# A change to a kernel

A Trainium2 kernel in raw Bass. Each change is traced through the code before it is run; then its result is given, and at the end why.

## The inputs

From the reference program:

~~~python
kernel_name = 'mk_decoder_postln_d2_seqx_r8_7ba2c5'
~~~

The reference program's inputs, by name, type and shape:

~~~text
x: float32 [4, 256, 128]
ctx_512: float32 [4, 1601, 64]
L0_attn_Wq: float32 [128, 128]
L0_attn_bq: float32 [128]
L0_attn_Wk: float32 [128, 128]
L0_attn_bk: float32 [128]
L0_attn_Wv: float32 [128, 128]
L0_attn_bv: float32 [128]
L0_attn_Wo: float32 [128, 128]
L0_attn_bo: float32 [128]
L0_xattn_Wk: float32 [128, 128]
L0_xattn_bk: float32 [128]
L0_xattn_Wq: float32 [128, 128]
L0_xattn_bq: float32 [128]
L0_xattn_Wv: float32 [128, 128]
L0_xattn_bv: float32 [128]
L0_xattn_Wck: float32 [64, 128]
L0_xattn_bck: float32 [128]
L0_xattn_Wcq: float32 [128, 128]
L0_xattn_bcq: float32 [128]
L0_xattn_Wcv: float32 [64, 128]
L0_xattn_bcv: float32 [128]
L0_xattn_Wp: float32 [128, 128]
L0_xattn_bp: float32 [128]
L0_ffn_Wg: float32 [8, 128]
L0_ffn_W1: float32 [8, 256, 128]
L0_ffn_b1: float32 [8, 256]
L0_ffn_W2: float32 [8, 256, 128]
L0_ffn_b2: float32 [8, 256]
L0_ffn_W3: float32 [8, 128, 256]
L0_ffn_b3: float32 [8, 128]
L1_attn_w_in: float32 [128, 256]
L1_attn_b_in: float32 [256]
L1_attn_w_gx: float32 [8, 32, 16]
L1_attn_b_gx: float32 [128]
L1_attn_w_ga: float32 [8, 32, 16]
L1_attn_b_ga: float32 [128]
L1_attn_a_real_param: float32 [128]
L1_attn_a_imag_param: float32 [128]
L1_attn_w_out: float32 [256, 128]
L1_attn_b_out: float32 [128]
L1_xattn_Wq: float32 [128, 128]
L1_xattn_bq: float32 [128]
L1_xattn_Wk: float32 [64, 128]
L1_xattn_bk: float32 [128]
L1_xattn_Wv: float32 [64, 128]
L1_xattn_bv: float32 [128]
L1_ffn_w1_w: float32 [512, 128]
L1_ffn_w1_s: float32 [512]
L1_ffn_w2_w: float32 [512, 128]
L1_ffn_w2_s: float32 [512]
L1_ffn_h1_w: float32 [512, 512]
L1_ffn_h1_s: float32 [512]
L1_ffn_h2_w: float32 [512, 512]
L1_ffn_h2_s: float32 [512]
L1_ffn_w3_w: float32 [128, 512]
L1_ffn_w3_s: float32 [128]
~~~

## The kernel

This version passes the check below. Parts that the changes do not touch are left out, as marked.

~~~python
from contextlib import ExitStack
import numpy as np
import concourse.bass as bass
from concourse import mybir
ALU = mybir.AluOpType
ACT = mybir.ActivationFunctionType
AX = mybir.AxisListType
F32 = mybir.dt.float32
BF16 = mybir.dt.bfloat16
F32R = mybir.dt.float32r
U32 = mybir.dt.uint32
NB, TQ, C = 4, 256, 128
T = NB * TQ
H, HD = 16, 8
TK, CC = 1601, 64
# ... lines 16 to 24 left out
E, DFF = 8, 256
HID = 512
CH = 512
NCH = T // CH
# ... lines 29 to 41 left out
EXP_LN = "natural_log_exp_and_others"
# ... lines 43 to 51 left out
def decoder_program(nc, a, out):
    persistent = ExitStack()
    with persistent:
        def keep(name, shape, dt=F32):
            return persistent.enter_context(nc.sbuf_tensor(name, shape, dt))
# ... lines 57 to 59 left out
        def sems(stack, *names):
            made = [sem_owner[0].enter_context(nc.semaphore(n)) for n in names]
            if sem_owner[0] is first_sems:
                first_named.extend(made)
            return made
        X = keep("X", [C, T])
        R = keep("R", [C, T])
# ... lines 67 to 69 left out
        col = {n: biases[:, i:i + 1] for i, n in enumerate(BIAS_COLUMNS)}
# ... lines 71 to 76 left out
        def ln_parts(stack, tag, psum_c, psum_v, r_ready, apart=False, buffers=None, first=0):
            sq, lnv, rstd = buffers or [stack.enter_context(nc.sbuf_tensor(f"{tag}_{n}", [C, T], F32)) for n in ("sq", "ln", "rstd")]
            centred, squared, var_ready, lnv_ready, rstd_ready, x_ready = sems(
# ... lines 80 to 109 left out
        later = {n: keep(f"w_{n}", a[n].shape) for n in ("wg", "iota")}
        slots_scope = ExitStack()
        persistent.enter_context(slots_scope)
        def slot(name, shape, dt):
            return slots_scope.enter_context(nc.sbuf_tensor(name, shape, dt))
# ... lines 115 to 121 left out
        def held(scope, name, shape, dt=F32):
            return scope.enter_context(nc.sbuf_tensor(name, shape, dt))
# ... lines 124 to 139 left out
        with ExitStack() as st:
# ... lines 141 to 166 left out
            ld_masks, later_in, raw_in, *parts_left = (persistent.enter_context(nc.semaphore(n)) for n in (
# ... lines 168 to 234 left out
            pe_ln, pe_ln2, act_ln, act_ln2, dve_ln, x_ready = ln_parts(st, "ln1", by_chunk[:, :, 0], by_chunk[:, :, 1], g_r,
                                                                       buffers=(qsq, *ln1_buffers))
# ... lines 237 to 255 left out
            with nc.Block() as block:
                @block.sync
                def _(sp):
# ... lines 259 to 281 left out
                    def load_split(kind, m):
# ... lines 283 to 285 left out
                        for e in range(2):
                            row = 16 * g + HD * e
                            dst = ks[s][head_rows(e)] if kind == "ks" else qq[s][head_rows(e), ("qc", "qs").index(kind)]
# ... lines 289 to 451 left out
                def _(pe):
# ... lines 453 to 639 left out
                    def half(h):
# ... lines 641 to 694 left out
                    def keep_clock(count):
                        constant = masks_b[:].rearrange("p i h n -> p (i h n)")
                        for i in range(count):
                            pe.matmul(ps[:, 0, :], constant[:, 0:128], constant[:, 0:512], start=True, stop=True)
# ... lines 699 to 723 left out
                def _(act):
# ... lines 725 to 731 left out
                    for c in range(NCH):
                        for i, (dst, bias) in enumerate(((qt, "bq0"), (kt, "bk0"))):
                            act.wait_ge(g_qk, 2 * c + i + 1)
                            act.activation(dst[:, c * CH:(c + 1) * CH], ps[:, 4 + 2 * c + i, :], ACT.Identity,
                                           bias=col[bias]).then_inc(g_qk_sb, 1)
                    def high(j):
# ... lines 738 to 743 left out
                        else:
                            act.activation(parts_of(j)[0], ps[:, j % 2, 0:w], ACT.Identity,
                                           bias=col[x_bias[kind]]).then_inc(j_hi, 1)
# ... lines 747 to 819 left out
                def _(dve):
# ... lines 821 to 827 left out
                    def own_values(c):
                        dve.wait_ge(g_v, c + 1)
                        dve.tensor_tensor(v0[:, 4 * c:4 * c + 4, 0:C], ps[:, 2 + c, :].rearrange("p (t n) -> p t n", t=4),
                                          bv0.unsqueeze(1).to_broadcast([128, 4, C]), ALU.add).then_inc(g_v_sb, 1)
# ... lines 832 to 834 left out
                    def rest(j):
# ... lines 836 to 844 left out
                        else:
                            dve.scalar_tensor_tensor(out=rem[:, j % 2, 0:w], in0=ps[:, j % 2, 0:w], scalar=col[x_bias[kind]],
                                                     in1=high, op0=ALU.add, op1=ALU.subtract).then_inc(j_rem, 1)
# ... lines 848 to 851 left out
                    def values(n):
                        dve.wait_ge(v_ps, n + 1)
                        if values_order[n][0] == "x":
                            b = values_order[n][1]
                            dve.tensor_tensor(vss[:, b], ps[:, 2 + n % 2, 0:2 * H * VW].rearrange(
                                "p (t g n) -> p g t n", t=2, g=NG), bv_x.rearrange("p (g n) -> p g n", g=NG).unsqueeze(
                                    2).to_broadcast([128, NG, 2, 4 * VW]), ALU.add).then_inc(v_sb, 1)
# ... lines 859 to 863 left out
                    def divide(b):
# ... lines 865 to 868 left out
                        dve.tensor_tensor(o_tok[:, 2 * b:2 * b + 2, :], o[:, :, 0:C],
                                          rden[:, 2 * b:2 * b + 2].unsqueeze(2).to_broadcast([128, 2, C]),
                                          ALU.mult).then_inc(g_otok, 1)
                    def residual(c):
                        dve.wait_ge(g_wo, c + 1)
                        dve.scalar_tensor_tensor(out=R[:, c * CH:(c + 1) * CH], in0=ps[:, 5 + 2 * c, :],
                                                 scalar=col["bo0"], in1=X[:, c * CH:(c + 1) * CH],
                                                 op0=ALU.add, op1=ALU.add).then_inc(g_r, 1)
# ... lines 877 to 910 left out
                    def reduce_half(m, i):
# ... lines 912 to 914 left out
                        if i < 12:
                            jt, c = i // 3, i % 3
                            dve.tensor_reduce(pm[:, m % 2, c, :, jt], banks, AX.X, ALU.max).then_inc(s1_read, 1)
                        elif i == 12:
                            dve.tensor_reduce(pm[:, m % 2, 3, :, :], banks[:, :, 0:4 * KLAST].rearrange("p e (i n) -> p e i n", i=4),
                                              AX.X, ALU.max).then_inc(s1_read, 1)
                        else:
                            t = i - 13
                            w = 128 * (t + 1)
                            dve.tensor_reduce(nm[:, :, 1, :].rearrange("p e (j t) -> p e j t", t=2)[:, :, :, t],
                                              banks[:, :, 0:2 * w].rearrange("p e (j n) -> p e j n", j=2),
                                              AX.X, ALU.max, negate=True).then_inc(s1_read, 1)
# ... lines 927 to 943 left out
                    def projected(c):
                        at = slice(c * CH, (c + 1) * CH)
                        dve.wait_ge(proj, c + 1)
                        dve.scalar_tensor_tensor(out=R[:, at], in0=ps[:, 4 + c, :], scalar=col["bp"], in1=X[:, at],
                                                 op0=ALU.add, op1=ALU.add).then_inc(b3_r, 1)
                    def last_normalise(n):
# ... lines 950 to 953 left out
                        dve.tensor_tensor(o, o, last_bc, ALU.mult).then_inc(last_scaled, 1)
                        dve.wait_ge(last_scaled, 2 * i + 2)
                        dve.tensor_tensor(o[:, 0:TQ], o[:, 0:TQ], o[:, TQ:2 * TQ], ALU.add).then_inc(last_ys, 1)
# ... lines 957 to 976 left out
        def right(name, shape, dt=F32):
            return persistent.enter_context(nc.sbuf_tensor(name, shape, dt, side="right"))
# ... lines 979 to 981 left out
        up_in, down_in = ([persistent.enter_context(nc.semaphore(f"{n}_in{s}")) for s in range(2)] for n in ("up", "down"))
        sem_owner[0] = persistent
        emit_rest(nc, a, out, keep, sems, first_sems, first_named, ln_parts, X, R, ctx_t, col, (outputs_scope, slots_scope), later,
                  (up_w, down_w, exp_bias, up_in, down_in, exp_scr), b3, comb_scr, ctx_scr)
def emit_rest(nc, a, out, keep, sems, first_sems, first_named, ln_parts, X, R, ctx_t, col, scopes, later, experts, b3,
# ... lines 987 to 995 left out
        for part in range(2):
            src = parts_of_all[part, bass.ds(e, 1), :, 2 * DFF:].rearrange("o p n -> (o p) n")
            sp.dma_start(down_w[s][part][:].bitcast(F32), src).then_inc(down_in[s], 16)
    for scope in scopes:
# ... lines 1000 to 1005 stand in the diff
    in_context = {n: over_context(ctx_t, 1 + i, F32) for i, n in enumerate(("h1w", "h2w"))}
# ... lines 1007 to 1012 stand in the diff
        idxf = sb("idxf", [128, 8, 8])
        w12 = sb("w12", [128, 8, 4])
        w2 = sb("w2", [128, 8, 1])
        c1 = sb("c1", [128, 8, E])
        c2 = sb("c2", [128, 8, E])
        comb = sb("comb", [128, 8, E])
        comb_t = sb("comb_t", [E, T])
        NF = DFF // 128
        comb_bc = [sb(f"comb_bc{s}", [128, T]) for s in range(2)]
        sg = sb("sg", [128, 2, CH])
        hv = sb("hv", [128, 2, CH])
        whole = sb("whole4", [128, 4, CH])
        hh = [sb(f"hh_{part}", [128, 4, CH], F32R) for part in ("high", "low")]
        xa = [sb(f"x4_{part}", [C, T], F32R) for part in ("high", "low")]
        ln_buffers = [sb(f"ln_{n}", [C, T]) for n in ("sq", "ln", "rstd")]
        ps = st.enter_context(nc.psum_tensor("ps4", [128, 8, 512], F32))
        (r_kept, gates, chain, expd, combs, comb_ps, comb_sb, first_ps, stored) = sems(
            st, "r_kept", "gates", "b3_chain", "expd", "combs", "comb_ps", "comb_sb", "first_ps", "stored")
        comb_in = sems(st, "comb_in0", "comb_in1")
        (x_high, x_low, full_done, high_done, later_in, gv_ready, sg_done, hv_done, h_done, w3_done, out_done, r_ready) = sems(
            st, "b4_x_high", "b4_x_low", "b4_full", "b4_high", "b4_later", "gv_ready", "sg_done", "hv_done", "h_done", "w3_done", "moe_out", "b4_r")
# ... lines 1034 to 1044 stand in the diff
                for s in range(2):
                    load_up(sp, s, s)
                    load_down(sp, s, s)
                def load_comb(e, s):
                    sp.dma_start(comb_bc[s][:], comb_scr[bass.ds(e, 1), :].to_broadcast([128, T])).then_inc(comb_in[s], 16)
# ... lines 1050 to 1053 left out
                with sp.Fori(1, E // 2) as i:
                    for s in range(2):
                        sp.wait_ge(gv_ready, i * (2 * NT) + (s - 1) * NT)
                        sp.wait_ge(full_done, i * (2 * NT) + (s - 1) * NT)
                        load_up(sp, i * 2 + s, s)
                        load_comb(i * 2 + s, s)
                        sp.wait_ge(w3_done, i * (2 * NT) + (H_FREE + (s - 1) * NT))
                        load_down(sp, i * 2 + s, s)
            @block.gpsimd
            def _(pool):
# ... lines 1064 to 1067 left out
                for n in LATER:
                    pool.dma_start(later[n][:], a[n]).then_inc(later_in, 16)
                pool.dma_start(ctx_2[:].bitcast(F32), ctx_scr.rearrange("part p b n -> (part p) b n")).then_inc(later_in, 16)
                for n, weight in in_context.items():
                    pool.dma_start(weight, a[n]).then_inc(later_in, 16)
                pool.wait_ge(later_in, 16 * (len(LATER) + 1 + len(in_context)))
            @block.tensor
            def _(pe):
                pe.sem_inc(w3_done, H_FREE)
                def route(c):
                    for t in range(4 * c, 4 * c + 4):
                        last = pe.matmul(GATES[:, t, :], X[:, t * 128:(t + 1) * 128], wg[:], start=True, stop=True)
                    last.then_inc(gates, 1)
# ... lines 1081 to 1083 left out
                def weights():
                    pe.wait_ge(combs, 1)
                    for c in range(NCH):
# ... lines 1087 to 1089 left out
                        last.then_inc(first_ps, 1)
# ... lines 1091 to 1094 left out
                def biases():
                    for c in range(NCH):
                        pe.wait_ge(comb_sb, c + 1)
                        pe.matmul(ps[:, 4 + c, :], b3[:], comb_t[:, c * CH:(c + 1) * CH], start=True, stop=False,
                                  skip_group_check=True)
                def passes(o, weight, x, start):
                    pe.matmul(o, weight[0], x[0], start=start, stop=False, skip_group_check=True)
# ... lines 1102 to 1108 stand in the diff
                    for m in range(2):
                        at = m * DFF + f * 128
                        last = passes(ps[:, 2 * m + k % 2, :], [w[:, at:at + 128] for w in up_w[s]],
# ... lines 1112 to 1118 stand in the diff
                    passes(ps[:, 4 + c, :], [w[:, f * 128:(f + 1) * 128] for w in down_w[s]], [h[:, k, :] for h in hh],
                           False).then_inc(w3_done, 1)
                def expert(i, s, before):
                    pe.wait_ge(up_in[s], i * 48 + 48)
                    for k in range(NT):
                        if before is None and k < NCH:
                            if k == 1:
                                pe.wait_ge(x2_ready, 1)
                                route(1)
                            pe.wait_ge(x_high, k + 1)
                            pe.wait_ge(x_low, k + 1)
                        up(i, s, k)
                        if before is None and k == NCH - 1:
                            weights()
                        if before is None and k == NT - 1:
                            biases()
                        if k == NT - 1:
                            down(i, s, 0)
                        elif before:
# ... lines 1138 to 1153 stand in the diff
                def x_part(c):
                    at = slice(c * CH, (c + 1) * CH)
                    act.activation(xa[0][:, at], X[:, at], ACT.Copy).then_inc(x_high, 1)
                x_part(0)
                act_ln2_c(1)
                act_ln2_v(1)
                act.wait_ge(x2_ready, 1)
                x_part(1)
                act.wait_ge(chain, DIFFERENCE)
# ... lines 1163 to 1169 stand in the diff
                                   bias=exp_bias[s][:, f:f + 1]).then_inc(sg_done, 1)
# ... lines 1171 to 1177 stand in the diff
                        gate(i, s, k)
                        if first and k == 1:
                            for c in range(NCH):
# ... lines 1181 to 1197 stand in the diff
                dve.sem_inc(hv_done, GV_FREE)
                def x_part(c):
                    at = slice(c * CH, (c + 1) * CH)
                    dve.wait_ge(x_high, c + 1)
                    dve.tensor_tensor(xa[1][:, at], X[:, at], xa[0][:, at], ALU.subtract).then_inc(x_low, 1)
# ... lines 1203 to 1205 left out
                def link(ins):
                    count[0] += 1
                    ins.then_inc(chain, 1)
                def linked(back=0):
                    dve.wait_ge(chain, count[0] - back)
                dve.wait_ge(gates, 2)
# ... lines 1212 to 1221 left out
                dve.wait_ge(expd, 1)
                link(dve.tensor_scalar(w12[:, :, 2:3], w12[:, :, 1:2], 1.0, None, ALU.add))
                linked(1)
                link(dve.tensor_tensor(c1[:], iota[:].rearrange("p (t e) -> p t e", t=8),
                                       idxf[:, :, 0:1].to_broadcast([128, 8, E]), ALU.is_equal))
                linked(1)
                link(dve.reciprocal(w12[:, :, 3:4], w12[:, :, 2:3]))
                link(dve.tensor_tensor(c2[:], iota[:].rearrange("p (t e) -> p t e", t=8),
                                       idxf[:, :, 1:2].to_broadcast([128, 8, E]), ALU.is_equal))
                linked(1)
                link(dve.tensor_tensor(w2[:], w12[:, :, 1:2], w12[:, :, 3:4], ALU.mult))
                link(dve.tensor_tensor(c1[:], c1[:], w12[:, :, 3:4].to_broadcast([128, 8, E]), ALU.mult))
                linked(1)
                link(dve.tensor_tensor(c2[:], c2[:], w2[:].to_broadcast([128, 8, E]), ALU.mult))
# ... lines 1236 to 1252 stand in the diff
                                      ALU.mult).then_inc(full_done, 1)
                def low_part(i, s, k):
                    dve.wait_ge(high_done, i * (2 * NT) + (s * NT + k + 1))
                    dve.tensor_tensor(hh[1][:, k, :], whole[:, k, :], hh[0][:, k, :],
                                      ALU.subtract).then_inc(h_done, 1)
# ... lines 1258 to 1260 left out
                for c in range(NCH):
# ... lines 1262 to 1264 left out
                for k in range(2):
                    scaled(0, 0, k)
                low_part(0, 0, 0)
                for k in range(2, NT):
# ... lines 1269 to 1290 stand in the diff
    with ExitStack() as st:
        def sb(name, shape, dt=F32):
# ... lines 1293 to 1299 stand in the diff
        prob = sb("prob6", [128, RING, 2, TQ])
        qk = sb("qk6", [2 * CC, 2, T], F32R)
        q = sb("q6", [C, T])
        total = sb("total6", [128, 2, 2, TQ])
        shift = sb("shift6", [128, 2, TQ])
        osb = sb("osb6", [128, 2, TQ])
        high_w, low_w = ({n: sb(f"{part}_{n}", a[n].shape, F32R) for n in FFN_WEIGHTS} for part in ("high", "low"))
        with ExitStack() as whole_scope:
            ffn_w = {n: whole_scope.enter_context(nc.sbuf_tensor(f"w_{n}", a[n].shape, F32))[:] for n in ("w12", "w3")}
        hidden_parts = [sb(f"hidden{i}", [128, NM, CH], F32R) for i in range(3)]
        ln_buffers = [sb(f"ln456_{n}", [C, T]) for n in ("sq", "ln", "rstd")]
# ... lines 1311 to 1322 stand in the diff
                                                                           buffers=ln_buffers)
        wq = later["wq6"]
        wk = later["wk6"]
        ones = later["ones6"]
        ctx_k = later["ctx_k"]
        wv, ident = later["wv6"], later["ident"]
        qk_high, qk_low = qk[:, 0, :], qk[:, 1, :]
        bkq = sb("bkq6", [128, 2 * NB])
        nm = sb("nm6", [128, 2 * NB])
        nm_b = sb("nm_b6", [128, 2 * NB])
        rden, att = (later["carry"][:, i * 2 * TQ:(i + 1) * 2 * TQ].rearrange("p (s q) -> p s q", s=2) for i in range(2))
        (q_ps, q_sb, qk_ps, qk_sb, s1_ready, s1_red, row_ps, row_sb, s2_ready, exp_done, av_done, o_sb, fin_ps,
         drec, added, att_done, r_ready, split, ffn_in, bkq_sb, nm_done, filled, qk_part, weight_high, bkq_ps) = sems(st, *[f"b6_{n}" for n in (
             "q_ps", "q_sb", "qk_ps", "qk_sb", "s1_ready", "s1_red", "row_ps", "row_sb", "s2_ready", "exp_done",
             "av_done", "o_sb", "fin_ps", "drec", "added", "att_done", "r", "split", "ffn_in", "bkq_sb", "nm_done", "filled", "qk_part", "weight_high", "bkq_ps")])
        pe_ln5, pe_ln5_v, act_ln5, act_ln5_v, dve_ln5, x5_ready = ln_parts(st, "ln5", s1[:, 0:2, :], s1[:, 2:4, :], r_ready,
                                                                   buffers=ln_buffers)
# ... lines 1340 to 1359 left out
        (x_split, full_done, high_done, g1_done, g2_done, up_ps, sg_done, ha_done, h1_ps, hb_done, h2_ps, hc_done, y_ps, r7_ready, stored) = sems(
            st, *[f"b7_{n}" for n in ("x_split", "full_done", "high_done", "g1_done", "g2_done", "up_ps", "sg_done", "ha_done", "h1_ps", "hb_done", "h2_ps", "hc_done", "y_ps",
                                      "r", "stored")])
        pe_ln, pe_ln2, act_ln, _, dve_ln, x_ready, act_log, act_exp = ln_parts(
            st, "ln6", ps[:, 4:6, :], ps[:, 6:8, :], r7_ready, apart=True, buffers=ln_buffers)
        tiles = [(c, m) for c in range(NCH) for m in range(NM)]
        with nc.Block() as block:
            @block.sync
            def _(sp):
                for c in range(NCH):
                    sp.wait_ge(x_ready, c + 1)
                    sp.dma_start(out[:, c * CH:(c + 1) * CH], X[:, c * CH:(c + 1) * CH]).then_inc(stored, 16)
                sp.wait_ge(stored, 16 * NCH)
            @block.gpsimd
            def _(pool):
                pool.wait_ge(states_ps, NCH)
                for n in ffn_w:
                    pool.dma_start(ffn_w[n], a[n]).then_inc(ffn_in, 16)
                pool.wait_ge(ffn_in, 16 * len(ffn_w))
                for k, (c, m) in enumerate(tiles):
                    pool.wait_ge(high_done, k + 1)
                    pool.tensor_tensor(ha[c][1][:, m, :], whole[:, k % 4, :], ha[c][0][:, m, :],
# ... lines 1382 to 1399 stand in the diff
                        pe.matmul(ps[:, 7, 0:3 * C], wgate[:, 0, 0, :], wgate_row, start=True, stop=True)
                pe.matmul(ps[:, 0, 0:C], later["wq6_t"][:], wk[:], start=True, stop=True)
                pe.matmul(ps[:, 0, C:C + 1], wk[:], col["bq6"], start=True, stop=True).then_inc(qk_w_ps, 1)
                def state_products(c, parts):
                    for i in parts:
                        pe.wait_ge(chain[c], PRODUCTS + i + 3)
                        last = pe.matmul(ps[:, 4 + c, :], wout[:, i // 2, :], v[("t1", "t2", "t5", "t6")[i]][:, c * CH:(c + 1) * CH],
                                         start=(i == 0), stop=(i == 3))
                        if i == 3:
                            last.then_inc(states_ps, 1)
                def query_products(c, bank):
                    pe.wait_ge(x4_ready, c + 1)
                    pe.matmul(ps[:, bank, :], qk_w[:, 0:C], X[:, c * CH:(c + 1) * CH], start=True, stop=True).then_inc(qk_ps, 1)
# ... lines 1413 to 1418 left out
                def queries(c, bank):
                    pe.matmul(ps[:, bank, :], wq[:], X[:, c * CH:(c + 1) * CH], start=True, stop=True).then_inc(q_ps, 1)
                def query_major(b, t):
                    n = 2 * b + t
                    if t == 0:
                        pe.wait_ge(qk_sb, 1 + b // (NB // NCH))
# ... lines 1425 to 1432 left out
                def max_row(b):
# ... lines 1434 to 1436 left out
                    if b == 1:
                        pe.wait_ge(bkq_sb, NCH)
# ... lines 1439 to 1456 left out
                def outputs(b, p):
                    k = b * PAIRS + p
                    pe.wait_ge(exp_done, k + 1)
                    for t in range(2 * p, min(2 * p + 2, NKT)):
                        m = 128 if t < NKT - 1 else KLAST
                        side = slice(CC * (t % 2), CC * (t % 2 + 1))
# ... lines 1463 to 1480 left out
                        done = passes(ps[:, UP[k % len(UP)][i], :], (high_w["w12"][:, i, :], low_w["w12"][:, i, :]), m,
                                      [part[c][:] for part in xa], True, True)
                    done.then_inc(up_ps, 1)
                pe.wait_ge(gate_sb, 2 * NCH)
# ... lines 1485 to 1507 stand in the diff
                for b in range(NB):
                    for p in range(PAIRS):
                        if p + 1 < PAIRS:
                            scores_t(b, p + 1)
# ... lines 1512 to 1517 left out
                        if b == 0 and p == 3:
                            pe.wait_ge(qk_sb, NCH)
# ... lines 1520 to 1563 left out
                for c in range(NCH):
# ... lines 1565 to 1567 left out
                                      [part[:, i, :] for part in hc[c]], i == 0, i == NM - 1)
                    done.then_inc(y_ps, 1)
                pe_ln(0)
                pe_ln(1)
                pe_ln2(0)
# ... lines 1573 to 1596 stand in the diff
                    act.activation(v["nrm"][:, s], v["ga"][:, s], ACT.Exp, scale=sp_[:, 6:7]).then_inc(mags, 1)
                    act.activation(v["mag"][:, s], v["ga"][:, s], ACT.Exp, scale=sp_[:, 5:6]).then_inc(mags, 1)
                for c in range(NCH):
                    s = slice(c * CH, (c + 1) * CH)
                    act.wait_ge(nrm_in, 2 * c + 2)
                    act.activation(v["nrm"][:, s], v["nrm"][:, s], ACT.Sqrt).then_inc(nrm_out, 1)
                act.preload_act_table(ACT.Sin)
                for c in range(NCH):
                    s = slice(c * CH, (c + 1) * CH)
# ... lines 1606 to 1616 stand in the diff
                act.activation(qk_w[:], ps[:, 0, 0:C + 1], ACT.Copy).then_inc(qk_w_sb, 1)
                act_ln4(0)
                act_ln4_v(0)
                def queries(c, bank):
                    act.wait_ge(q_ps, c + 1)
                    act.activation(q[:, c * CH:(c + 1) * CH], ps[:, bank, :], ACT.Identity, bias=col["bq6"]).then_inc(q_sb, 1)
# ... lines 1623 to 1627 left out
                def shifts(k):
# ... lines 1629 to 1631 left out
                    if k < 2:
                        act.wait_ge(*((qk_sb, 1), (r4_ready, NCH))[k])
# ... lines 1634 to 1639 left out
                for b in range(NB):
                    for p in range(PAIRS):
# ... lines 1642 to 1648 left out
                        act.activation(prob[0:m, k % RING].rearrange("p i q -> p (i q)")[:, 0:w], s2[0:m, k % 2, 0:w],
                                       ACT.Exp).then_inc(exp_done, 1)
# ... lines 1651 to 1668 left out
                for k, (c, m) in enumerate(tiles):
# ... lines 1670 to 1672 left out
                    act.activation(sg[:, k % 2, :], ps[:, UP[k % len(UP)][0], :], ACT.Silu, scale=col[f"s1_{m}"]).then_inc(sg_done, 1)
# ... lines 1674 to 1679 left out
                def gelus(scale, banks, ready, done, read, read_before):
                    for k, (c, m) in enumerate(tiles):
# ... lines 1682 to 1686 left out
                        act.activation(whole[:, k % 4, :], ps[:, banks[k % 2], :], ACT.Gelu,
                                       scale=col[f"{scale}_{m}"]).then_inc(done, 1)
# ... lines 1689 to 1692 left out
                act.preload_act_table_set("natural_log")
                act_ln(0)
                act_ln(1)
                act_log(0)
                act_log(1)
                act.preload_act_table_set(EXP_LN)
                act_exp(0)
# ... lines 1700 to 1712 stand in the diff
                    count[c] += 1
                def last_step(c):
                    dve.wait_ge(chain[c], count[c])
                def before_last(c):
# ... lines 1717 to 1723 stand in the diff
                    last_step(c)
                    step(c, dve.tensor_tensor(w["t1"], w["tau"], w["tk"], ALU.subtract))
                    last_step(c)
                    step(c, dve.tensor_scalar(w["thi"], w["t1"], ROUND12, ROUND12, ALU.add, ALU.subtract))
                    last_step(c)
                    step(c, dve.tensor_tensor(w["tlo"], w["t1"], w["thi"], ALU.subtract))
                    before_last(c)
                    step(c, dve.tensor_tensor_scan(w["chi"], w["carry"], w["thi"], 0.0, ALU.mult, ALU.add))
                    before_last(c)
                    step(c, dve.tensor_tensor_scan(w["clo"], w["carry"], w["tlo"], 0.0, ALU.mult, ALU.add))
                    before_last(c)
                    step(c, dve.tensor_scalar(w["tk"], w["chi"], ROUND, ROUND, ALU.add, ALU.subtract))
# ... lines 1736 to 1738 left out
                    step(c, dve.tensor_tensor(w["tau"], w["t1"], w["clo"], ALU.add))
                    assert count[c] == THETA
                def norms(c):
                    w = by_chunk[c]
                    dve.wait_ge(mags, 2 * c + 2)
                    dve.memset(w["mag"][:, ::TQ], 0.0)
                    dve.tensor_scalar(w["t2"], w["nrm"], -1.0, 1.0, ALU.mult, ALU.add).then_inc(nrm_in, 1)
                    dve.wait_ge(nrm_in, 2 * c + 1)
                    dve.tensor_scalar(w["nrm"], w["t2"], 1e-6, None, ALU.max).then_inc(nrm_in, 1)
                def inputs(c):
                    w = by_chunk[c]
                    dve.wait_ge(nrm_out, c + 1)
                    step(c, dve.tensor_tensor(w["gx"], w["nrm"], w["gx"], ALU.mult))
                    last_step(c)
                    step(c, dve.tensor_tensor(w["xre"], w["xre"], w["gx"], ALU.mult))
                    step(c, dve.tensor_tensor(w["xim"], w["xim"], w["gx"], ALU.mult))
                    assert count[c] == INPUTS
                def states(c):
                    w = by_chunk[c]
                    dve.wait_ge(trig, 3 * c + 3)
                    step(c, dve.scalar_tensor_tensor(out=w["sn"], in0=w["s"], scalar=2.0, in1=w["c"], op0=ALU.mult, op1=ALU.mult))
# ... lines 1760 to 1775 left out
                    dve.tensor_tensor_scan(w["xre"], w["mag"], w["t1"], 0.0, ALU.mult, ALU.add).then_inc(chain[c], 1)
# ... lines 1777 to 1779 left out
                    dve.tensor_tensor_scan(w["xim"], w["mag"], w["t3"], 0.0, ALU.mult, ALU.add).then_inc(chain[c], 1)
# ... lines 1781 to 1793 left out
                def output(c):
                    dve.wait_ge(states_ps, c + 1)
                    dve.scalar_tensor_tensor(out=R[:, c * CH:(c + 1) * CH], in0=ps[:, 4 + c, :], scalar=col["b_out"],
                                             in1=X[:, c * CH:(c + 1) * CH], op0=ALU.add, op1=ALU.add).then_inc(r4_ready, 1)
                def split_x(c):
                    at = slice(c * CH, (c + 1) * CH)
                    dve.wait_ge(x5_ready, c + 1)
                    dve.tensor_copy(xa[0][c][:], X[:, at]).then_inc(x_split, 1)
                    dve.wait_ge(x_split, 2 * c + 1)
                    dve.tensor_tensor(xa[1][c][:], X[:, at], xa[0][c][:], ALU.subtract).then_inc(x_split, 1)
                def split_qk(c, bank):
                    at = slice(c * CH, (c + 1) * CH)
                    dve.wait_ge(qk_ps, c + 1)
                    dve.tensor_scalar(qk_high[:, at], ps[:, bank, :], qk_w[:, C:C + 1], None, ALU.add).then_inc(qk_part, 1)
                    dve.wait_ge(qk_part, c + 1)
                    dve.scalar_tensor_tensor(out=qk_low[:, at], in0=ps[:, bank, :], scalar=qk_w[:, C:C + 1], in1=qk_high[:, at],
                                             op0=ALU.add, op1=ALU.subtract).then_inc(qk_sb, 1)
                def add(b, p):
                    k = b * PAIRS + p
                    dve.wait_ge(exp_done, k + 1)
                    if p == 1:
                        if b >= 2:
                            dve.wait_ge(fin_ps, b - 1)
                        dve.tensor_tensor(total[:, b % 2], prob[:, (k - 1) % RING], prob[:, k % RING], ALU.add).then_inc(added, 1)
                    elif p:
                        dve.wait_ge(added, (PAIRS - 1) * b + p - 1)
                        rows, sides = (slice(0, 128), slice(0, 2)) if p < PAIRS - 1 else (slice(0, KLAST), slice(0, 1))
                        dve.tensor_tensor(total[rows, b % 2, sides], total[rows, b % 2, sides], prob[rows, k % RING, sides],
                                          ALU.add).then_inc(added, 1)
# ... lines 1823 to 1825 left out
                def maxima(b, tiles):
# ... lines 1827 to 1833 left out
                    if t:
                        dve.wait_ge(bkq_sb, 1 + b // (NB // NCH))
# ... lines 1836 to 1859 left out
                for b in range(NB):
# ... lines 1861 to 1882 left out
                    dve.tensor_tensor(att[:, b % 2, :], fin[:, 0:TQ], rden[:, b % 2, :], ALU.mult).then_inc(att_done, 1)
# ... lines 1884 to 1887 left out
                    if b % 2:
                        last.then_inc(r_ready, 1)
# ... lines 1890 to 1921 left out
LATER = ("win", "wgate", "wout", "carry", "wq6", "wq6_t", "wk6", "wv6", "ones6", "ctx_k")
FFN_WEIGHTS = ("w12", "h1w", "h2w", "w3")
BIAS_COLUMNS = ("bq0", "bk0", "bo0", "bks", "bqs", "bqc", "bp", "eps", "a_real", "one", "b_in0", "b_in1", "bgx", "bga",
                "half_pi", "a_imag", "b_out", "bq6", "bk6", "bv6", *[f"{n}_{m}" for n in ("s1", "s2", "sh1", "sh2") for m in range(4)], "s3")
def laid_out(i):
# ... lines 1927 to 1945 left out
    def value_bias(name):
        bias = value_columns(f[name][None])
# ... lines 1948 to 1976 left out
    gates = np.zeros((2, 2 * C, C), f4)
# ... lines 1978 to 2017 left out
~~~

## The check

Each version is built for the chip and then run in the instruction-level simulator with its race detector on. The run must end, and the outputs must be finite and agree with the reference within bounds. A version can fail by a data race, a semaphore race, a deadlock, NaN or inf, wrong values, a read of memory that it has not written, or a refusal by the build. The simulator fills memory that was never written with NaN and refuses most reads of bytes that still belong to an earlier tile. The race detector takes semaphore waits and drains, with what follows from them, as order. Queue order serves between TensorE's matmuls and transposes, except in the row-tile case below; on another engine it does not order a compute instruction's write after an earlier compute instruction's read, whatever the distance. It also counts as data races, when nothing orders them, two engines on one PSUM bank and 32-partition quadrant, reads included; two matmuls from different row tiles of one tiling mode into one bank and quadrant; and two Pool instructions in which different Q7 cores both read or both write the same 16 partitions, the cores being counted from each operand's start partition. A wait on an engine's compute instruction covers its earlier compute instructions. Most reads of SBUF or PSUM bytes last written under another tensor's name are refused, padding included.

## Change 1, to the kernel above

~~~diff
--- before.py
+++ after.py
@@ -1000,6 +1000,7 @@
         scope.close()
     later.update({n: keep(f"w_{n}", a[n].shape) for n in LATER})
     ctx_2 = keep("ctx_2", [2 * CC, NB, TKE], F32R)
+    sp_ = keep("sp_", [C, 8])
     NM = HID // 128
     def over_context(tensor, n, dt):
         return tensor[:].bitcast(dt).rearrange("p b k -> p (b k)")[:, n * NM * CH:(n + 1) * NM * CH].rearrange("p (m n) -> p m n", m=NM)
@@ -1007,6 +1008,7 @@
     with ExitStack() as st:
         def sb(name, shape, dt=F32):
             return st.enter_context(nc.sbuf_tensor(name, shape, dt))
+        x_first = {n: sb(f"{n}_first", [C, T]) for n in ("xre", "xim")}
         wg, ident, iota = (later[n] for n in ("wg", "ident", "iota"))
         top = sb("top", [128, 8, 8])
         idx = sb("idx", [128, 8, 8], U32)
@@ -1034,11 +1036,14 @@
         pe_ln2_c, pe_ln2_v, act_ln2_c, act_ln2_v, dve_ln2, x2_ready = ln_parts(
             st, "ln2", ps[:, 4:6, :], ps[:, 6:8, :], r_kept, buffers=ln_buffers, first=1)
         pe_ln, pe_ln2, act_ln, act_ln2, dve_ln, x_ready = ln_parts(
-            st, "ln3", ps[:, 0:2, :], ps[:, 2:4, :], r_ready, buffers=ln_buffers)
+            st, "ln3", ps[:, 6:8, :], ps[:, 4:6, :], r_ready, buffers=ln_buffers)
         GV_FREE, H_FREE = 2, 4
         GATES, FIRST, TURNED = ps[:, 6, 0:8 * E].rearrange("p (t e) -> p t e", t=8), ps[:, 6:8, :], ps[0:E, 4:6, :]
         tiles = [(f, c) for f in range(NF) for c in range(NCH)]
+        chunk_tiles = [(f, c) for c in range(NCH) for f in range(NF)]
         NT = len(tiles)
+        def tile(i, s, k):
+            return (chunk_tiles if isinstance(i, int) and i == E // 2 - 1 and s == 1 else tiles)[k]
         with nc.Block() as block:
             @block.sync
             def _(sp):
@@ -1102,7 +1107,7 @@
                     pe.matmul(o, weight[0], x[1], start=False, stop=False, skip_group_check=True)
                     return pe.matmul(o, weight[1], x[0], start=False, stop=True, skip_group_check=True)
                 def up(i, s, k):
-                    f, c = tiles[k]
+                    f, c = tile(i, s, k)
                     done = i * (2 * NT) + (s * NT + k + 1)
                     pe.wait_ge(sg_done, done)
                     pe.wait_ge(hv_done, done)
@@ -1112,7 +1117,7 @@
                                       [x[:, c * CH:(c + 1) * CH] for x in xa], True)
                     last.then_inc(gv_ready, 1)
                 def down(i, s, k):
-                    f, c = tiles[k]
+                    f, c = tile(i, s, k)
                     pe.wait_ge(h_done, i * (2 * NT) + (s * NT + k + 1))
                     if k == 0:
                         pe.wait_ge(down_in[s], i * 32 + 32)
@@ -1138,16 +1143,23 @@
                             down(*before, k + 1)
                 expert(0, 0, None)
                 expert(0, 1, (0, 0))
-                with pe.Fori(1, E // 2) as i:
+                with pe.Fori(1, E // 2 - 1) as i:
                     expert(i, 0, (i - 1, 1))
                     expert(i, 1, (i, 0))
-                for k in range(1, NT):
-                    down(E // 2 - 1, 1, k)
-                pe.wait_ge(r_ready, 2)
+                last = E // 2 - 1
+                expert(last, 0, (last - 1, 1))
+                expert(last, 1, (last, 0))
+                for k in range(1, NT - 1):
+                    down(last, 1, k)
                 pe_ln(0)
+                down(last, 1, NT - 1)
+                pe_ln2(0)
                 pe_ln(1)
-                pe_ln2(0)
                 pe_ln2(1)
+                pe.wait_ge(later_in, 16 * (len(LATER) + 1 + len(in_context)))
+                pe.wait_ge(x_ready, 1)
+                for i in range(2):
+                    pe.matmul(ps[:, i, :], later["win"][:, i, :], X[:, 0:CH], start=True, stop=True).then_inc(first_ps, 1)
             @block.scalar
             def _(act):
                 act.sem_inc(sg_done, GV_FREE)
@@ -1163,7 +1175,7 @@
                 act.activation(w12[:, :, 1:2], w12[:, :, 0:1], ACT.Exp).then_inc(expd, 1)
                 act.preload_act_table(ACT.Silu)
                 def gate(i, s, k):
-                    f = tiles[k][0]
+                    f = tile(i, s, k)[0]
                     act.wait_ge(gv_ready, i * (2 * NT) + (s * NT + k + 1))
                     act.wait_ge(hv_done, i * (2 * NT) + (s * NT + k + 1))
                     act.activation(sg[:, k % 2, :], ps[:, k % 2, :], ACT.Silu,
@@ -1171,7 +1183,7 @@
                 def high_part(i, s, k):
                     act.wait_ge(full_done, i * (2 * NT) + (s * NT + k + 1))
                     act.activation(hh[0][:, k, :], whole[:, k, :], ACT.Copy).then_inc(high_done, 1)
-                def expert(i, s, first=False):
+                def expert(i, s, first=False, last=False):
                     act.wait_ge(up_in[s], i * 48 + 48)
                     gate(i, s, 0)
                     for k in range(1, NT):
@@ -1181,17 +1193,28 @@
                                 act.wait_ge(first_ps, c + 1)
                                 act.activation(comb_bc[0][:, c * CH:(c + 1) * CH], FIRST[:, c, :], ACT.Copy).then_inc(comb_in[0], 8)
                         high_part(i, s, k - 1)
+                    if last:
+                        act.preload_act_table_set(EXP_LN)
                     high_part(i, s, NT - 1)
                 expert(0, 0, True)
                 expert(0, 1)
-                with act.Fori(1, E // 2) as i:
+                with act.Fori(1, E // 2 - 1) as i:
                     for s in range(2):
                         expert(i, s)
-                act.preload_act_table_set(EXP_LN)
+                for s in range(2):
+                    expert(E // 2 - 1, s, last=s == 1)
+                act.activation(sp_[:, 0:1], col["a_real"], ACT.Abs).then_inc(expd, 1)
+                act.wait_ge(expd, 2)
+                act.activation(sp_[:, 1:2], sp_[:, 0:1], ACT.Exp, scale=-1.0).then_inc(expd, 1)
+                act.wait_ge(expd, 3)
+                act.activation(sp_[:, 2:3], sp_[:, 1:2], ACT.Ln, bias=col["one"]).then_inc(expd, 1)
                 act_ln(0)
+                act_ln2(0)
                 act_ln(1)
-                act_ln2(0)
                 act_ln2(1)
+                for i, (n, b) in enumerate((("xre", "b_in0"), ("xim", "b_in1"))):
+                    act.wait_ge(first_ps, NCH + i + 1)
+                    act.activation(x_first[n][:, 0:CH], ps[:, i, :], ACT.Identity, bias=col[b])
             @block.vector
             def _(dve):
                 dve.sem_inc(r_kept, NCH)
@@ -1236,17 +1259,17 @@
                 linked()
                 dve.tensor_tensor(comb[:], c1[:], c2[:], ALU.add).then_inc(combs, 1)
                 def weighted(i, s, k):
-                    f, c = tiles[k]
+                    f, c = tile(i, s, k)
                     gated(i, s, k)
                     scaled(i, s, k)
                 def gated(i, s, k):
-                    f, c = tiles[k]
+                    f, c = tile(i, s, k)
                     dve.wait_ge(sg_done, i * (2 * NT) + (GV_FREE + s * NT + k + 1))
                     dve.scalar_tensor_tensor(out=hv[:, k % 2, :], in0=ps[:, 2 + k % 2, :],
                                              scalar=exp_bias[s][:, NF + f:NF + f + 1],
                                              in1=sg[:, k % 2, :], op0=ALU.add, op1=ALU.mult).then_inc(hv_done, 1)
                 def scaled(i, s, k):
-                    f, c = tiles[k]
+                    f, c = tile(i, s, k)
                     dve.wait_ge(hv_done, i * (2 * NT) + (GV_FREE + s * NT + k + 1))
                     dve.wait_ge(w3_done, i * (2 * NT) + (s * NT + k + 1))
                     dve.tensor_tensor(whole[:, k, :], hv[:, k % 2, :], comb_bc[s][:, c * CH:(c + 1) * CH],
@@ -1269,22 +1292,34 @@
                     weighted(0, 0, k)
                     low_part(0, 0, k - 1)
                 low_part(0, 0, NT - 1)
-                def expert(i, s):
+                def expert(i, s, last=False):
                     dve.wait_ge(comb_in[s], i * 16 + 16)
                     dve.wait_ge(up_in[s], i * 48 + 48)
                     weighted(i, s, 0)
                     for k in range(1, NT):
                         weighted(i, s, k)
                         low_part(i, s, k - 1)
+                    if last:
+                        residual(0)
                     low_part(i, s, NT - 1)
+                def residual(c):
+                    dve.wait_ge(w3_done, H_FREE + (E - 1) * NT + NF * (c + 1))
+                    dve.tensor_tensor(R[:, c * CH:(c + 1) * CH], ps[:, 4 + c, :], X[:, c * CH:(c + 1) * CH],
+                                      ALU.add).then_inc(r_ready, 1)
                 expert(0, 1)
-                with dve.Fori(1, E // 2) as i:
+                with dve.Fori(1, E // 2 - 1) as i:
                     for s in range(2):
                         expert(i, s)
-                dve.wait_ge(w3_done, H_FREE + E * NT)
-                for c in range(NCH):
-                    dve.tensor_tensor(R[:, c * CH:(c + 1) * CH], ps[:, 4 + c, :], X[:, c * CH:(c + 1) * CH],
-                                      ALU.add).then_inc(r_ready, 1)
+                for s in range(2):
+                    expert(E // 2 - 1, s, last=s == 1)
+                residual(1)
+                dve.wait_ge(expd, 4)
+                link(dve.tensor_scalar(sp_[:, 3:4], col["a_real"], 0.0, None, ALU.max))
+                linked()
+                link(dve.tensor_tensor(sp_[:, 4:5], sp_[:, 3:4], sp_[:, 2:3], ALU.add))
+                linked()
+                dve.tensor_scalar(sp_[:, 5:6], sp_[:, 4:5], -8.0, None, ALU.mult)
+                dve.tensor_scalar(sp_[:, 6:7], sp_[:, 4:5], -16.0, None, ALU.mult)
                 dve_ln(0)
                 dve_ln(1)
     first_sems.close()
@@ -1293,7 +1328,7 @@
             return st.enter_context(nc.sbuf_tensor(name, shape, dt))
         RING = 4
         win, wgate, wout, carry = (later[n] for n in ("win", "wgate", "wout", "carry"))
-        names = ("tau", "tk", "chi", "clo", "gx", "ga", "nrm", "xre", "xim", "mag", "thi", "tlo", "s", "c", "sn", "cs",
+        names = ("xre", "xim", "tau", "tk", "chi", "clo", "gx", "ga", "nrm", "mag", "thi", "tlo", "s", "c", "sn", "cs",
                  "t1", "t2", "t3", "t4")
         with ExitStack() as states_scope:
             v = {n: states_scope.enter_context(nc.sbuf_tensor(f"r_{n}", [C, T], F32)) for n in names}
@@ -1311,12 +1346,12 @@
         v.update(t5=v["thi"], t6=v["tlo"], sq=v["ga"], carry=carry)
         by_chunk = [{n: t[:, c * CH:(c + 1) * CH] for n, t in v.items()} for c in range(NCH)]
         THETA, INPUTS, PRODUCTS = 10, 13, 20
-        sp_ = sb("sp_", [C, 8])
+        GATE_ORDER, GATE_AT = (1, 0), (2, 6)
         qk_w = sb("qk_w", [C, C + 1])
         ps = st.enter_context(nc.psum_tensor("ps5", [128, 8, 512], F32))
         s1, s2, o_ps, fin = ps[:, 0:4, :], ps[:, 4:6, :], ps[:, 6, :], ps[:, 7, :]
-        (xh, xh_sb, gate_ps, gate_sb, spc, spe, spd, mags, nrm_in, nrm_out, trig, states_ps, r4_ready, act_chain, qk_w_ps, qk_w_sb) = sems(
-            st, "xh", "xh_sb", "gate_ps", "gate_sb", "spc", "spe", "spd", "mags", "nrm_in", "nrm_out", "trig", "states_ps", "b5_r",
+        (xh, xh_sb, gate_ps, gate_sb, mags, nrm_in, nrm_out, trig, states_ps, r4_ready, act_chain, qk_w_ps, qk_w_sb) = sems(
+            st, "xh", "xh_sb", "gate_ps", "gate_sb", "mags", "nrm_in", "nrm_out", "trig", "states_ps", "b5_r",
             "b5_act", "qk_w_ps", "qk_w_sb")
         chain = sems(st, "b5_chain0", "b5_chain1")
         pe_ln4, pe_ln4_v, act_ln4, act_ln4_v, dve_ln4, x4_ready = ln_parts(st, "ln4", ps[:, 6:8, :], ps[:, 0:2, :], r4_ready,
@@ -1382,18 +1417,18 @@
                                        ALU.subtract).then_inc(ha_done, 1)
             @block.tensor
             def _(pe):
-                for c in range(NCH):
-                    for i in range(2):
-                        pe.matmul(ps[:, 2 * c + i, :], win[:, i, :], X[:, c * CH:(c + 1) * CH],
-                                  start=True, stop=True).then_inc(xh, 1)
-                for c in range(NCH):
-                    pe.wait_ge(xh_sb, 2 * c + 2)
-                    for i in range(2):
+                def gate_products(c):
+                    for i in GATE_ORDER:
                         for half, x in enumerate(("xre", "xim")):
                             side = slice(64 * half, 64 * (half + 1))
-                            last = pe.matmul(ps[side, 4 + 2 * c + i, :], wgate[:, i, half, side], v[x][:, c * CH:(c + 1) * CH],
+                            last = pe.matmul(ps[side, GATE_AT[c] + i, :], wgate[:, i, half, side], v[x][:, c * CH:(c + 1) * CH],
                                              start=True, stop=True)
                         last.then_inc(gate_ps, 1)
+                gate_products(0)
+                for i in range(2):
+                    pe.matmul(ps[:, 4 + i, :], win[:, i, :], X[:, CH:2 * CH], start=True, stop=True).then_inc(xh, 1)
+                pe.wait_ge(xh_sb, 2)
+                gate_products(1)
                 wgate_row = wgate[:].rearrange("p i h n -> p (i h n)")[:, 0:3 * C]
                 def keep_clock(count):
                     for i in range(count):
@@ -1485,23 +1520,22 @@
                 pe.wait_ge(chain[0], INPUTS + 1)
                 keep_clock(8)
                 state_products(0, range(4))
-                keep_clock(2)
+                keep_clock(1)
                 pe_ln4(0)
-                keep_clock(2)
+                keep_clock(1)
                 pe_ln4_v(0)
-                keep_clock(6)
+                keep_clock(3)
                 pe.wait_ge(qk_w_sb, 1)
                 query_products(0, 4)
                 queries(0, 5)
-                keep_clock(1)
                 query_major(0, 0)
                 bias_products(0, 6)
-                keep_clock(6)
+                keep_clock(1)
                 query_major(0, 1)
-                state_products(1, range(3))
-                keep_clock(2)
+                state_products(1, range(2))
+                keep_clock(1)
                 max_row(0)
-                state_products(1, (3,))
+                state_products(1, (2, 3))
                 pe.wait_ge(row_sb, 1)
                 scores_t(0, 0)
                 pe_ln4(1)
@@ -1573,24 +1607,19 @@
                 pe_ln2(1)
             @block.scalar
             def _(act):
+                act.preload_act_table(ACT.Sigmoid)
+                def gates(c):
+                    for n, i in enumerate(GATE_ORDER):
+                        dst, b = (("gx", "bgx"), ("ga", "bga"))[i]
+                        act.wait_ge(gate_ps, 2 * c + n + 1)
+                        act.activation(v[dst][:, c * CH:(c + 1) * CH], ps[:, GATE_AT[c] + i, :], ACT.Sigmoid,
+                                       bias=col[b]).then_inc(gate_sb, 1)
+                gates(0)
+                for i, (dst, b) in enumerate((("xre", "b_in0"), ("xim", "b_in1"))):
+                    act.wait_ge(xh, i + 1)
+                    act.activation(v[dst][:, CH:2 * CH], ps[:, 4 + i, :], ACT.Identity, bias=col[b]).then_inc(xh_sb, 1)
+                gates(1)
                 act.preload_act_table_set(EXP_LN)
-                act.activation(sp_[:, 0:1], col["a_real"], ACT.Abs).then_inc(act_chain, 1)
-                act.wait_ge(act_chain, 1)
-                act.activation(sp_[:, 1:2], sp_[:, 0:1], ACT.Exp, scale=-1.0).then_inc(act_chain, 1)
-                act.wait_ge(act_chain, 2)
-                act.activation(sp_[:, 2:3], sp_[:, 1:2], ACT.Ln, bias=col["one"]).then_inc(spc, 1)
-                for c in range(NCH):
-                    for i, (dst, b) in enumerate((("xre", "b_in0"), ("xim", "b_in1"))):
-                        act.wait_ge(xh, 2 * c + i + 1)
-                        act.activation(v[dst][:, c * CH:(c + 1) * CH], ps[:, 2 * c + i, :], ACT.Identity,
-                                       bias=col[b]).then_inc(xh_sb, 1)
-                for c in range(NCH):
-                    for i, (dst, b) in enumerate((("gx", "bgx"), ("ga", "bga"))):
-                        act.wait_ge(gate_ps, 2 * c + i + 1)
-                        act.activation(v[dst][:, c * CH:(c + 1) * CH], ps[:, 4 + 2 * c + i, :], ACT.Sigmoid,
-                                       bias=col[b]).then_inc(gate_sb, 1)
-                act.preload_act_table_set(EXP_LN)
-                act.wait_ge(spd, 1)
                 for c in range(NCH):
                     s = slice(c * CH, (c + 1) * CH)
                     act.wait_ge(gate_sb, 2 * c + 2)
@@ -1606,11 +1635,11 @@
                     act.wait_ge(chain[c], THETA)
                     act.activation(v["tk"][:, s], v["tau"][:, s], ACT.Abs).then_inc(act_chain, 1)
                     act.activation(v["s"][:, s], v["tau"][:, s], ACT.Sin, scale=PI).then_inc(trig, 1)
-                    act.wait_ge(act_chain, 2 * c + 3)
+                    act.wait_ge(act_chain, 2 * c + 1)
                     act.activation(v["c"][:, s], v["tk"][:, s], ACT.Sin, scale=-PI, bias=col["half_pi"]).then_inc(trig, 1)
                     act.wait_ge(trig, 3 * c + 1)
                     act.activation(v["sq"][:, s], v["s"][:, s], ACT.Square).then_inc(act_chain, 1)
-                    act.wait_ge(act_chain, 2 * c + 4)
+                    act.wait_ge(act_chain, 2 * c + 2)
                     act.activation(v["cs"][:, s], v["sq"][:, s], ACT.Identity, scale=-2.0, bias=col["one"]).then_inc(trig, 1)
                 act.preload_act_table_set(EXP_LN)
                 act.wait_ge(qk_w_ps, 1)
@@ -1700,13 +1729,6 @@
                 act_exp(1)
             @block.vector
             def _(dve):
-                dve.wait_ge(spc, 1)
-                dve.tensor_scalar(sp_[:, 3:4], col["a_real"], 0.0, None, ALU.max).then_inc(spe, 1)
-                dve.wait_ge(spe, 1)
-                dve.tensor_tensor(sp_[:, 4:5], sp_[:, 3:4], sp_[:, 2:3], ALU.add).then_inc(spe, 1)
-                dve.wait_ge(spe, 2)
-                dve.tensor_scalar(sp_[:, 5:6], sp_[:, 4:5], -8.0, None, ALU.mult)
-                dve.tensor_scalar(sp_[:, 6:7], sp_[:, 4:5], -16.0, None, ALU.mult).then_inc(spd, 1)
                 count = [0] * NCH
                 def step(c, ins):
                     ins.then_inc(chain[c], 1)
@@ -1717,7 +1739,7 @@
                     dve.wait_ge(chain[c], count[c] - 1)
                 def phases(c):
                     w = by_chunk[c]
-                    dve.wait_ge(gate_sb, 2 * c + 2)
+                    dve.wait_ge(gate_sb, 2 * c + 1)
                     step(c, dve.tensor_scalar(w["tau"], w["ga"], col["a_imag"], 1.0 / (2.0 * PI), ALU.mult, ALU.mult))
                     last_step(c)
                     step(c, dve.tensor_scalar(w["tk"], w["tau"], ROUND, ROUND, ALU.add, ALU.subtract))
~~~

### Trace

**Step 1. Hunks in order.**
- `sp_` moves from a block-5 `sb` to a persistent `keep`, [C, 8].
- `x_first` adds `xre_first` and `xim_first`, [C, T] F32, as the first tensors of the expert block's stack.
- ln3 swaps its banks from 0:2 / 2:4 to 6:8 / 4:6. `chunk_tiles` and `tile(i, s, k)` are added.
- `up` and `down` use `tile`.
- PE: the `Fori` ends one trip earlier, the last pair is unrolled, layer norm is interleaved, and two `win` matmuls go into banks 0 and 1 on `first_ps`.
- ACT: `gate` uses `tile`. The softplus part (`sp_` 0 to 2) moves here on `expd`, and two activations write `x_first`.
- DVE: `residual(c)` is split by chunk, and `sp_` 3 to 6 are computed here.
- Block 5: `names` is reordered with `xre`, `xim` first. Semaphores `spc`, `spe`, `spd` go. `GATE_ORDER` and `GATE_AT` appear.
- Block 5 PE: `gate_products(0)` comes first, and `win` is applied to chunk 1 only. `keep_clock` counts and the `state_products` split change.
- Block 5 ACT: sigmoids come first, and `act_chain` waits fall by 2. DVE: the `sp_` code is removed, and `phases` waits `2 * c + 1`.

**Step 2. Tile order.** NF = 2 and NCH = 2, so NT = 4. `tiles` is (0,0),(0,1),(1,0),(1,1) and `chunk_tiles` is (0,0),(1,0),(0,1),(1,1). Inside a `Fori`, `i` is not an int, so `tile` gives `tiles`. With i = 3, s = 1 it gives `chunk_tiles` on PE, ACT and DVE alike. The call `expert(last, 0, (last - 1, 1))` carries i = 2, which gives `tiles`, matching what DVE did inside its loop. The three engines agree on f and c.

**Step 3. Can `residual(0)` run before chunk 0 is complete?** It waits `H_FREE + (E - 1) * NT + NF * (c + 1)` = 4 + 28 + 2 = 34. `w3_done` starts at 4, seven experts add 28, and the last expert's k = 0 and k = 1 add 2. Both are chunk 0. For c = 1 the wait is 36, which is k = 3. The counts fit.

**Step 4. Deadlock around `pe_ln(0)`?** PE does down k = 1, 2, then `pe_ln(0)`, then down k = 3. DVE does `weighted(3)`, `low_part(2)`, `residual(0)`, `low_part(3)`. `residual(0)` needs down 0 and 1, which need `low_part(0)` and `low_part(1)`, both earlier on DVE. ACT's `high_part(3)` precedes `act_ln(0)`. Down 3 needs `low_part(3)`, which waits only for `high_done`. No cycle appears in the printed lines. The waits inside `ln_parts` are left out.

**Step 5. PSUM banks.** Do the accumulators in banks 4 and 5 meet ln3? `ln_parts` takes a mean part in 6:8 and a variance part in 4:6. The variance product of chunk 0 writes bank 4 only once R chunk 0 exists, thus after `residual(0)` read bank 4; chunk 1 is alike with bank 5. Banks 6 and 7 last carried `GATES` and `FIRST`, whose reads are long past through `comb_in`. The new `win` matmuls write banks 0 and 1 after `pe.wait_ge(x_ready, 1)`. The last readers there are the Silu gates, which precede `hv_done`, the last `w3_done` and so that normalisation. Operands are SBUF fp32 and outputs are one bank each, which is legal for TensorE.

**Step 6. `sp_` chain.** `expd` is 1 from the routing Exp. Abs makes it 2 and ACT waits 2; Exp makes it 3 and ACT waits 3; Ln makes it 4 and DVE waits 4. DVE's own `link`/`linked()` pairs order columns 3 to 5. The Trainium skill's Vector page warns that queue order alone leaves a same-engine read after a write unsafe, and here each such read has a wait. The removed `spc`, `spe` and `spd` waits are replaced by these plus the end of the block, with block 5 reading `sp_` under the same tensor name.

**Step 7. New `win` products.** `first_ps` is raised NCH = 2 times in `weights()`, then to 3 and 4. ACT waits `NCH + i + 1` = 3, 4. `win` is in `LATER`, and PE waits `later_in` for all 13 DMAs. X chunk 0 is ready at `x_ready` 1, while DVE may be writing chunk 1, which is disjoint. ACT writes `x_first[n][:, 0:CH]`, that is, bytes 0 to 2047 per partition of `xre_first` and `xim_first`.

**Step 8. Who writes block 5's chunk 0 of `xre`?** The first PE instruction is in `gate_products(0)`: `pe.matmul(ps[side, GATE_AT[c] + i, :], wgate[:, i, half, side], v[x][:, c * CH:(c + 1) * CH], ...)` with c = 0, so it reads `v["xre"][:, 0:512]`. Here `v = {n: states_scope.enter_context(nc.sbuf_tensor(f"r_{n}", [C, T], F32)) for n in names}`, so the tensor is `r_xre`. Writers of `r_xre` before that read: the before version had ACT Identity writing both chunks, but the new loop writes only `v[dst][:, CH:2 * CH]`. DVE's `inputs` and `states` write it much later, behind `nrm_out` and `trig`. No wait precedes `gate_products(0)`.
The only producer of the wanted values is ACT writing `xre_first` in the expert block.

**Step 9. Does address equality rescue it?** `x_first` is first in its stack and `xre`, `xim` are first in the next, both 4096 bytes per partition, so the stack allocator would plausibly put `r_xre` on the bytes of `xre_first`. The bytes would hold the right numbers, and on the chip this would work. But they were last written under the name `xre_first`, whose scope is closed, and the check refuses most reads of bytes last written under another tensor's name. If instead the addresses differ, `r_xre[:, 0:512]` holds either never-written memory or another tensor's data. `v.update(...)` renames only t5, t6, sq and carry, so nothing ties `xre` back to `x_first`. Both branches end at the same class of fault.

**Step 10. Remaining places.** `GATE_ORDER` (1, 0) puts `ga` first, so `phases` waiting `gate_sb >= 2c + 1` gets `ga`. `norms` still follows `mags`, which ACT issues after `2 * c + 2`. Gate banks are 2, 3 and 6, 7, with `win` for chunk 1 in 4, 5; no bank is shared. `xh_sb` reaches 2 before `gate_products(1)`. `act_chain` now counts Abs 1, Square 2 for c = 0 and 3, 4 for c = 1, matching 2c + 1 and 2c + 2. `keep_clock` writes bank 7 only after `pe.wait_ge(gate_sb, 2 * NCH)`. For space, 8 KiB per partition is added in the expert block; the total cannot be formed from the printed lines.

**Step 11. Weighing.** The expert block should run through. Block 5's first matmul on `r_xre` chunk 0 then has no writer under that name on any schedule, so the fault is certain once reached. A space refusal of the 8 KiB is only a possibility. The forecast is a refused read of bytes belonging to an earlier tensor.

Verdict before the run: it reads memory that it has not written, or goes out of bounds (chance of passing: 4 in 100).

### Result

The version read memory that it had not written, or went out of bounds.

~~~text
RuntimeError: Attempt to read data for sbuf tensor r_xre (id: 111) accessed memory that's potentially conflicting with
  - xre_first (line 1010, 
~~~

## Trying a fix

Steps 8 and 9 found this fault: the refused tensor is `r_xre` (id 111), the earlier owner `xre_first` (line 1010); the message is cut there. `xim` has the same slip. One allocation per name must span both blocks, without extra space later.

~~~diff
--- before.py
+++ after.py
@@ -1006,8 +1006,9 @@
         return tensor[:].bitcast(dt).rearrange("p b k -> p (b k)")[:, n * NM * CH:(n + 1) * NM * CH].rearrange("p (m n) -> p m n", m=NM)
     in_context = {n: over_context(ctx_t, 1 + i, F32) for i, n in enumerate(("h1w", "h2w"))}
+    states_scope = ExitStack()
+    x_first = {n: states_scope.enter_context(nc.sbuf_tensor(f"r_{n}", [C, T], F32)) for n in ("xre", "xim")}
     with ExitStack() as st:
         def sb(name, shape, dt=F32):
             return st.enter_context(nc.sbuf_tensor(name, shape, dt))
-        x_first = {n: sb(f"{n}_first", [C, T]) for n in ("xre", "xim")}
         wg, ident, iota = (later[n] for n in ("wg", "ident", "iota"))
         top = sb("top", [128, 8, 8])
@@ -1331,6 +1332,6 @@
         names = ("xre", "xim", "tau", "tk", "chi", "clo", "gx", "ga", "nrm", "mag", "thi", "tlo", "s", "c", "sn", "cs",
                  "t1", "t2", "t3", "t4")
-        with ExitStack() as states_scope:
-            v = {n: states_scope.enter_context(nc.sbuf_tensor(f"r_{n}", [C, T], F32)) for n in names}
+        with states_scope:
+            v = {n: x_first[n] if n in x_first else states_scope.enter_context(nc.sbuf_tensor(f"r_{n}", [C, T], F32)) for n in names}
         prob = sb("prob6", [128, RING, 2, TQ])
         qk = sb("qk6", [2 * CC, 2, T], F32R)
~~~

Writer and reader now use the same `r_xre` and `r_xim`. They open before the expert stack and close with the other state tensors before `prob` is allocated, so neither block needs more space than the failing version and the nesting stays last in, first out. What remains is a fault hidden behind the refusal: the reordered `names` shift which state tensors `prob`, `qk` and `q` overlie, and left-out waits guard that reuse. A pass is likely. Chance of passing: 82 in 100.

The patched version passed the check.

The pass confirms that the two shared allocations end the refusal and that nothing hidden behind it stops the check. The patch adds no wait and gives up no part of the change. `xim` is mended in the same lines. The forecast's remark on waits guarding the reuse guessed at left-out lines. The patched version was not run on a chip, and no hunk was tested alone.

## Why change 1 failed

The rule comes from the check: most reads of bytes last written under another tensor's name are refused, whatever values they hold. In the earlier passing kernel, ACT wrote both chunks of `v[dst]` in block 5, and the wait on `xh_sb` ordered the gate products after them.

A chip, which knows no tensor names, would likely read correct data at the shared addresses; this is not run. The repair makes that sharing explicit. By the printed lines the patched program does the same work in the same order, so the patch only quiets the check.

On a chip. Only the checker objects to this; by the code and the pages no harm to the result on a chip follows (not run).

The trace in hindsight. The forecast was right. Step 8 decided it by listing the writers of `r_xre` before `gate_products(0)`; step 9 added the name rule. The counts in steps 3, 6 and 7 hold when recounted: 34 for `residual(0)` and 36 for `residual(1)`, `expd` 1 to 4, `first_ps` 3 and 4, and 13 DMAs on `later_in`. The result settles step 9's open branch: the bytes did overlap `xre_first`. Steps 4 and 5 rested on the left-out body of `ln_parts`; the patched version keeps those orders and passed. The possible space refusal in step 11 did not occur: the failing version got as far as the read, and the patched version holds the same 8 KiB in the expert block.

To carry over. When a change moves the producer of all or part of a tensor into an earlier scope, check that the later reader uses the same tensor object, since this checker refuses most reads of SBUF or PSUM bytes last written under another tensor's name, even where a new tensor is placed on the same bytes.
